# A change to a kernel

A Trainium2 kernel in Tile. Each change is traced through the code before it is run; then its result is given, and at the end why.

## The inputs

The reference program's inputs, by name, type and shape:

~~~text
x: float32 [4096, 256]
adj: int32 [4096, 4096]
L0_gnn_W1: float32 [8, 256, 32]
L0_gnn_a1: float32 [8, 64]
L0_gnn_W2: float32 [8, 256, 32]
L0_gnn_a2: float32 [8, 64]
L1_gnn_w_qkv: float32 [256, 768]
L1_gnn_w_proj: float32 [256, 256]
L1_gnn_b_proj: float32 [256]
L1_gnn_w1: float32 [256, 1024]
L1_gnn_b1: float32 [1024]
L1_gnn_w2: float32 [1024, 256]
L1_gnn_b2: float32 [256]
L1_gnn_g1: float32 [256]
L1_gnn_be1: float32 [256]
L1_gnn_g2: float32 [256]
L1_gnn_be2: float32 [256]
~~~

## The kernel

This version passes the check below. Parts that the changes do not touch are left out, as marked.

~~~python
from contextlib import ExitStack
import concourse.bass as bass
import concourse.tile as tile
from concourse import mybir
from concourse.masks import make_identity
from concourse._compat import with_exitstack
F32 = mybir.dt.float32
BF = mybir.dt.bfloat16
F16 = mybir.dt.float16
F8 = mybir.dt.float8e4
I32 = mybir.dt.int32
I8 = mybir.dt.int8
# ... lines 13 to 17 left out
PSUM = bass.MemoryType.PSUM
DRAM = bass.MemoryType.DRAM
P = 128
# ... lines 21 to 45 left out
):
    nc = tc.nc
    N, D = x.shape
    H, _, O = gat_w1.shape
    F = w1.shape[1]
    NT = N // P
# ... lines 52 to 54 left out
    NNB = N // NB
# ... lines 56 to 62 left out
    const = ctx.enter_context(tc.tile_pool(name="const", bufs=1))
# ... lines 64 to 72 left out
    ident_f = const.tile([P, P], F32, name="ident_f")
    make_identity(nc, ident_f)
# ... lines 75 to 87 left out
    with tc.tile_pool(name="ps_x", bufs=4, space=PSUM) as ps_x:
        for q in range(NT // 4):
# ... lines 90 to 93 left out
            for c in range(DC):
                pt = ps_x.tile([P, NB], F32, name="pt")
                for t in range(4):
                    nc.tensor.transpose(
                        pt[:, t * P : (t + 1) * P],
                        x_nat[:, 4 * q + t, c * P : (c + 1) * P],
                        ident_f,
                    )
                nc.vector.tensor_copy(feat_a[:, c, q * NB : (q + 1) * NB], pt)
# ... lines 103 to 105 left out
    def to_rows(dst, cols, k, ps_pool):
        for q in range(NT // 8):
            pr = ps_pool.tile([KR, 8, P], BF, name="pr", tag="turn")
# ... lines 109 to 111 left out
    def load_rows(pool, t, first):
        v = pool.tile([P, N], BF, name="v")
        if first:
# ... lines 115 to 121 left out
    def load_cols(pool, nb, outside):
        chunks = []
        for k in range(NMC):
# ... lines 125 to 127 left out
            chunks.append(b)
        return chunks
    def row_peaks(peak, t, v, score, ps_pool, pool):
        part = pool.tile([P, H, NNB], F32, name="part")
        for w in range(NNB):
            cols = slice(w * NB, (w + 1) * NB)
            for hp in range(H // 2):
                ps = ps_pool.tile([P, 2, NB], F32, name="ps_peak")
                for j in range(2):
                    nc.tensor.matmul(ps[:, j, :], ident, v[:, cols], start=True, stop=False)
                for j in range(2):
                    score(ps[:, j, :], 2 * hp + j, cols)
                nc.vector.tensor_reduce(part[:, 2 * hp : 2 * hp + 2, w], ps, AX.X, ALU.max)
# ... lines 141 to 161 left out
    def put_values(v_sb, t, ps):
        nc.scalar.copy(
            v_sb[:, t, :].rearrange("p (q b o) -> p q b o", b=3, o=O)[:, :, 0:3:2, :],
            ps.rearrange("p (q b o) -> p q b o", b=2, o=O),
# ... lines 166 to 171 left out
    def gat_layer(src_t, dst_t, w, a, first):
        with ExitStack() as layer:
# ... lines 174 to 200 left out
            with ExitStack() as scope:
                rows = scope.enter_context(tc.tile_pool(name="rows", bufs=3))
                work = scope.enter_context(tc.tile_pool(name="peak_work", bufs=2))
                once = scope.enter_context(tc.tile_pool(name="peak_once", bufs=1))
                ps_t = scope.enter_context(tc.tile_pool(name="ps_t", bufs=2, space=PSUM))
                ps_p = scope.enter_context(tc.tile_pool(name="ps_p", bufs=3, space=PSUM))
                peak = once.tile([P, NT, H], F32, name="peak")
                for t in range(NT):
                    pw = ps_t.tile([P, 2 * H], F32, name="pw", tag="turn")
# ... lines 210 to 226 left out
                def add_dst(ps, h, cols):
                    nc.tensor.matmul(
                        ps, select[:, h, :], dst_rows[:, cols], start=False, stop=True
                    )
                stage = None
                for t in range(NT):
                    v = load_rows(rows, t, first)
                    if first:
                        if t % 2 == 0:
                            stage = work.tile([P, NT, 2 * P], BF, name="stage")
                        for q in range(NT // 8):
                            pt = ps_t.tile([P, 8, P], BF, name="pv", tag="turn")
                            for m in range(8):
                                mt = 8 * q + m
                                nc.tensor.transpose(pt[:, m, :], v[:, mt * P : (mt + 1) * P], ident)
                            nc.scalar.copy(
                                stage[:, 8 * q : 8 * q + 8, t % 2 * P : (t % 2 + 1) * P], pt
# ... lines 244 to 260 left out
            ps_s = layer.enter_context(tc.tile_pool(name="ps_s", bufs=2, space=PSUM))
# ... lines 262 to 288 left out
            for nb in range(NNB):
# ... lines 290 to 295 left out
                for c in range(DC):
                    num = tail.tile([P, NB], F32, name="num")
                    den = tail.tile([P, NB], F32, name="den")
                    for hp in range(c * HC // 2, (c + 1) * HC // 2):
# ... lines 300 to 315 left out
                        for mt in range(NT):
                            ps = ps_s.tile([P, 2, NB], F32, name="ps")
                            e = work.tile([P, 2, NB], F32, name="e", bufs=4)
                            for j in range(2):
                                h = 2 * hp + j
                                nc.tensor.matmul(
                                    ps[:, j, :],
# ... lines 323 to 327 left out
                                nc.tensor.matmul(
                                    ps[:, j, :],
# ... lines 330 to 350 left out
                            nc.vector.tensor_tensor(e, e, ps, op=ALU.add)
# ... lines 352 to 444 left out
        for nb in range(NNB):
# ... lines 446 to 476 left out
    with ExitStack() as scope:
        rows = scope.enter_context(tc.tile_pool(name="t_rows", bufs=3))
# ... lines 479 to 481 left out
        ps_t = scope.enter_context(tc.tile_pool(name="t_ps_t", bufs=2, space=PSUM))
        peak = once.tile([P, NT, H], F32, name="t_peak")
        for t in range(NT):
            v = load_rows(rows, t, False)
            to_bias(v, ALU.is_equal)
            def add_qk(ps, h, cols):
                nc.tensor.matmul(
                    ps,
# ... lines 490 to 501 left out
    ps_s = ctx.enter_context(tc.tile_pool(name="t_ps_s", bufs=2, space=PSUM))
    ps_a = ctx.enter_context(tc.tile_pool(name="t_ps_a", bufs=2, space=PSUM))
    ps_m = ctx.enter_context(tc.tile_pool(name="t_ps_m", bufs=2, space=PSUM))
    for nb in range(NNB):
# ... lines 506 to 510 left out
        for c in range(DC):
            den = ln.tile([P, NB], F32, name="t_den", tag="dev")
            for hp in range(c * HC // 2, (c + 1) * HC // 2):
                av = ps_a.tile([P, NB], F32, name="av")
                for mt in range(NT):
                    ps = ps_s.tile([P, 2, NB], F32, name="ps")
                    for j in range(2):
                        nc.tensor.matmul(
                            ps[:, j, :],
# ... lines 520 to 524 left out
                    for j in range(2):
                        nc.tensor.matmul(
                            ps[:, j, :],
# ... lines 528 to 532 left out
                    for j in range(2):
                        h = 2 * hp + j
                        nc.tensor.matmul(
                            ps[:, j, :],
# ... lines 537 to 542 left out
                    nc.scalar.activation(e, ps, AF.Exp)
# ... lines 544 to 561 left out
        HB = NB // 2
        for u in range(2):
# ... lines 564 to 577 left out
            for t in range(HB // P):
# ... lines 579 to 589 left out
                for c in range(DC):
                    nc.tensor.matmul(
                        po[:, c * P : (c + 1) * P],
                        res[:, c, at : at + P],
                        ident_f,
# ... lines 595 to 630 left out
TILES = ((8, 8, 8, 8), (8, 8, 8, 8))
# ... lines 632 to 635 left out
        self.nc, self.blocks, self.tiles = nc, blocks, tiles
    def load(self, to, at, cols=slice(None)):
# ... lines 638 to 648 left out
def graph_attention(
# ... lines 650 to 657 left out
    rows_p,
    ident_f,
    handed,
):
    nc = tc.nc
    N = adj.shape[0]
    H, D, O = weights[0][0].shape
    DC = D // P
    NT = N // P
    NL = len(weights)
    STARTS = [block_starts(tiles) for tiles in TILES]
    BT = max(max(tiles) for tiles in TILES)
    W = BT * P
    HB = 512
    NW = W // HB
    G = 4
    PER = HB // P
    NG = NT // G
    V1 = O + 1
    VW = 2 * V1
    dram = ctx.enter_context(tc.tile_pool(name="g_dram", bufs=1, space=DRAM))
    s_d = [dram.tile([H, N], F32, name=f"s_d{l}") for l in range(NL)]
    keep = ctx.enter_context(tc.tile_pool(name="g_keep", bufs=1))
    some = ctx.enter_context(tc.tile_pool(name="g_some", bufs=2))
# ... lines 682 to 684 left out
    ep = ctx.enter_context(tc.tile_pool(name="g_ep", bufs=1))
    ps = ctx.enter_context(tc.tile_pool(name="g_ps", bufs=1, space=PSUM))
# ... lines 687 to 690 left out
    vst = [keep.tile([P, G, H, 2 * VW], F16, name=f"vst{q}") for q in range(NG)]
    def turn_bank(shape, dtype):
        return ps.tile(shape, dtype, name="turn", tag="turn", bufs=2)
    def banks_of(order):
        left = list(order)
        def bank():
            k = left.pop(0)
            if k is None:
                return turn_bank([P, 512], F32)
            return ps.tile([P, 512], F32, name=f"bank{k}")
# ... lines 701 to 706 left out
    pt = turn_bank([P, HB], F32)
    nc.tensor.matmul(pt[:, 0:2], once, tiny, start=True, stop=True)
    nc.vector.tensor_scalar(checks.column(), pt[:, 0:1], 2.0**-20, None, op0=ALU.is_equal)
    bits = keep.tile([P, P], F16, name="g_bits")
    seen = keep.tile([P, 3], F32, name="g_seen")
    for at, pattern in ((0, 0x38), (32, 0x8000), (64, 0x3880), (96, 0x80)):
        nc.vector.memset(bits[at : at + 32].bitcast(U16), pattern)
    pt = turn_bank([P, P], F16)
    nc.tensor.transpose(pt, bits, ident_h)
    for k, pattern in enumerate((0x38, 0x8000, 0x3880)):
        nc.vector.tensor_scalar(
            seen[:, k : k + 1], pt[:, 32 * k : 32 * k + 1].bitcast(U16), float(pattern), None,
# ... lines 719 to 723 left out
    def mask_load(nb, c, i, r=None):
        if r is None:
            r = rows_p.tile([P, 2, G * P], I32, name="g_adj", bufs=3)
        at = STARTS[0][nb] * P + i * 2 * P
        nc.sync.dma_start(
            r,
            adj[at : at + 2 * P, c * G * P : (c + 1) * G * P].rearrange("(k r) m -> k r m", r=2),
        )
        loaded[nb, c, i] = r
    def mask_clip(nb, c, i, load=True):
        v = rows_p.tile([P, G * P, 2], F8, name="adj_8", bufs=5)
        nc.vector.tensor_scalar(
            v.rearrange("p m r -> p r m"),
            loaded.pop((nb, c, i)),
            1.0,
            -(2.0**-30),
            op0=ALU.min,
            op1=ALU.max,
            saturate=False,
        )
        clipped[nb, c, i] = v.rearrange("p m r -> p (m r)").bitcast(F16)
        if load:
            load_ahead(1)
    turned = {}
    def turn_out(nb, c, i):
        if i == 0:
            pool, name = (mask_p, "mask") if nb == 0 else (stage_p, "stage")
            built[nb, c] = pool.tile([P, NW, G, HB], F8, name=name)
            if nb == 0:
                masks.setdefault((0, 0), []).append(built[nb, c])
        v = clipped.pop((nb, c, i))
        pt = turn_bank([P, G, P], F16)
        for m in range(G):
            nc.tensor.transpose(pt[:, m, :], v[:, m * P : (m + 1) * P], ident_h)
        turned[nb, c, i] = pt
    def turn_in(nb, c, i):
        pt = turned.pop((nb, c, i))
        to = built[nb, c][:, i // 2].bitcast(U16)
        nc.scalar.activation(to[:, :, i % 2 * P : (i % 2 + 1) * P], pt.bitcast(U16), AF.Copy)
        if i % 2 == 1:
            w = STARTS[0][nb] // PER + i // 2
            nc.sync.dma_start(
                mask_d[w][c], built[nb, c][:, i // 2].rearrange("p g n -> p (g n)").bitcast(U8)
            )
    def mask_turn(nb, c, i):
        turn_out(nb, c, i)
        turn_in(nb, c, i)
    def mask_fetch(l, nb, c):
        b = mask_p.tile([P, NW, G, HB], F8, name="mask")
        first = STARTS[l][nb] // PER
        for i in range(NW):
            nc.sync.dma_start(
                b[:, i].rearrange("p g n -> p (g n)").bitcast(U8), mask_d[first + i][c]
            )
        masks.setdefault((l, nb), []).append(b)
# ... lines 779 to 782 left out
    def weights_load(l):
# ... lines 784 to 789 left out
        L.w_ext = keep.tile([P, DC, D + 2 * H], F32, name="g_w_ext")
        for c in range(DC):
            nc.sync.dma_start(
                L.w_ext[:, c, 0:D].rearrange("p (h o) -> p h o", o=O),
                w[:, c * P : (c + 1) * P, :].rearrange("h p o -> p h o"),
            )
        L.terms = keep.tile([P, 2, NT, H], F32, name=f"g_terms{l}")
        L.negd = L.terms[:, 1]
        L.r = keep.tile([P, NT, H], F32, name=f"g_r{l}")
        L.tops = keep.tile([P, NT], F32, name=f"g_tops{l}")
        L.ft = {}
        layers.append(L)
    def weights_steps(l):
        L = layers[l]
        values_ = L.w_ext[:, :, 0:D]
        terms = L.w_ext[:, :, D:].rearrange("p c (k h) -> p c k h", k=2)
        held = {}
        def step_times(k):
            wa = some.tile([P, H, 2, V1], F32, name="g_prod").rearrange("p h i v -> p (h i v)")
            held[k] = wa[:, : DC * D].rearrange("p (c h o) -> p c h o", c=DC, o=O)
            nc.vector.tensor_tensor(
                held[k],
                values_.rearrange("p c (h o) -> p c h o", o=O),
                L.a_sb[:, :, k, :].unsqueeze(1).to_broadcast([P, DC, H, O]),
                op=ALU.mult,
            )
        def step_sums(k):
            nc.vector.tensor_reduce(terms[:, :, k, :], held.pop(k), AX.X, ALU.add)
        def step_ends():
            nc.vector.tensor_scalar(terms[:, :, 1, :], terms[:, :, 1, :], -1.0, None, op0=ALU.mult)
            nc.vector.tensor_scalar(values_, values_, UP, None, op0=ALU.mult)
        steps = []
        for k in range(2):
            steps += [lambda k=k: step_times(k), lambda k=k: step_sums(k)]
        return steps + [step_ends]
    def rows_ahead(l, q, width=D):
        if q < NG:
            r = coming_rows[l, q] = rows_p.tile([P, G, D], F32, name="g_rows")
            rows[l].load(r[:, :, :width], G * q, slice(0, width))
    def preparation(l, q, bank, first=False):
        L = layers[l]
        held = {}
        def features_out(c):
            if c == 0:
                L.ft[q] = stage_p.tile([P, DC, HB], F32, name="g_ft", tag="stage")
            pt = held["f", c] = bank()
            for t in range(G):
                nc.tensor.transpose(
                    pt[:, t * P : (t + 1) * P], coming_rows[l, q][:, t, c * P : (c + 1) * P], ident_f
                )
            if c == DC - 1:
                del coming_rows[l, q]
                if (l > 0 or q > 1) and (l == 0 or q + 1 < NG - 2):
                    rows_ahead(l, q + 1)
        def features_in(c):
            nc.scalar.copy(L.ft[q][:, c, :], held.pop(("f", c)))
        def values_out(t):
            pv = held["v", t] = bank()
            for c in range(DC):
                nc.tensor.matmul(
                    pv[:, : D + 2 * H],
                    L.ft[q][:, c, t * P : (t + 1) * P],
                    L.w_ext[:, c, :],
                    start=(c == 0),
                    stop=(c == DC - 1),
                )
        def values_in(t):
            at = G * q + t
            pv = held.pop(("v", t))
            big = some.tile([P, 2, H], F32, name="g_big", bufs=4)
            for i, scale in enumerate((-1.0, -LRELU)):
                nc.scalar.activation(big[:, i, :], pv[:, D + H : D + 2 * H], AF.Exp, scale=scale)
            nc.scalar.activation(L.r[:, at, :], pv[:, D : D + H], AF.Exp, scale=LRELU - 1.0)
            nc.scalar.copy(
                L.terms[:, :, at, :], pv[:, D : D + 2 * H].rearrange("p (k h) -> p k h", k=2)
            )
            nc.vector.tensor_reduce(
                L.tops[:, at : at + 1], pv[:, :D], AX.X, ALU.max, apply_absolute_value=True
            )
            if l == 0 and q != 1:
# ... lines 870 to 875 stand in the diff
            nc.vector.tensor_tensor(
                prod[:, :, :, :O],
                pv[:, :D].rearrange("p (h o) -> p h o", o=O).unsqueeze(2).to_broadcast([P, H, 2, O]),
# ... lines 879 to 892 stand in the diff
            nc.gpsimd.tensor_tensor(halves[:, :, 1, :], part, halves[:, :, 0, :], op=ALU.subtract)
        def term_rows_out():
            pr = held["r"] = bank()[: G * H, :P]
            nc.tensor.transpose(
                pr, L.terms[:, 0, G * q : G * (q + 1)].rearrange("p t h -> p (t h)"), ident_f
            )
        def term_rows_in():
            sr = some.tile([G * H, P], F32, name="g_sr", bufs=1)
            nc.scalar.copy(sr, held.pop("r"))
            for t in range(G):
                at = (G * q + t) * P
                nc.sync.dma_start(s_d[l][:, at : at + P], sr[t * H : (t + 1) * H])
        features = [(lambda c=c: features_out(c), lambda c=c: features_in(c)) for c in range(DC)]
        values = [(lambda t=t: values_out(t), lambda t=t: values_in(t)) for t in range(G)]
        splits = [lambda t=t: split(t) for t in range(G)]
        return features, values, splits, (term_rows_out, term_rows_in)
    def check_values(l):
        L = layers[l]
        for values_, bound in (
            (L.tops, VALUE_MAX * UP),
            (L.negd, DST_MAX),
            (L.r.rearrange("p t h -> p (t h)"), R_MAX),
        ):
            checks.below(some, values_, bound)
    later = []
    def take(n):
        return [step for _ in range(min(n, len(later))) for step in later.pop(0)]
    def s_spread(q, j, bank):
        L = layers[0]
        pt = bank()
        for c in range(DC):
            nc.tensor.matmul(
                pt,
                L.w_ext[:, c, D + j : D + j + 1].to_broadcast([P, P]),
                L.ft[q][:, c, :],
                start=(c == 0),
                stop=(c == DC - 1),
            )
        nc.scalar.copy(s_of[0, 0, 0][:, j, q * HB : (q + 1) * HB], pt)
    def s_fetch(l, nb, p):
        s_b = s_p.tile([P, 2, W], F32, name="s_b")
        first, n = STARTS[l][nb] * P, TILES[l][nb] * P
        for j in range(2):
            row = s_d[l][2 * p + j : 2 * p + j + 1, first : first + n]
            nc.sync.dma_start(s_b[:, j, :n], spread(row, [[0, P], [1, n]]))
# ... lines 938 to 949 stand in the diff
            mt = g * G + k
            for j in heads:
                to = t8[:, j, :, k, :]
                s = s_b[:, j, :].rearrange("p (w n) -> p w n", n=HB)
                negd = L.negd[:, mt, 2 * p + j : 2 * p + j + 1]
                if (j == 1 or mt in more) and not (i == 0 and k < 2):
                    nc.scalar.activation(to.bitcast(I8), s, AF.Sign, bias=negd, scale=-1.0)
                else:
                    nc.vector.tensor_scalar(
                        to, s, negd, -1.0, op0=ALU.is_ge, op1=ALU.mult, saturate=False
                    )
        def mask():
            both = t8.rearrange("p j w g n -> p j (w g n)").bitcast(I32)
            m32 = masks[l, nb][g].rearrange("p w g n -> p (w g n)").bitcast(I32)
            for j, u in enumerate(u8.get(i, ())):
                nc.vector.scalar_tensor_tensor(
                    u.rearrange("p w g n -> p (w g n)").bitcast(I32),
                    t8[:, j].rearrange("p w g n -> p (w g n)").bitcast(I32),
                    -1, m32, op0=ALU.bitwise_xor, op1=ALU.bitwise_and,
                )
            nc.vector.scalar_tensor_tensor(
                both, m32.unsqueeze(1).to_broadcast(list(both.shape)), SIGNS, both,
                op0=ALU.bitwise_or, op1=ALU.bitwise_and,
            )
        if i == 0:
            return [lambda k=k, j=j: step(k, (j,)) for j in range(2) for k in range(G)] + [mask]
        return [lambda k=k: step(k) for k in range(G)] + [mask]
    def pair_end(l, nb, p, ev):
        L = layers[l]
        n = TILES[l][nb]
        first = STARTS[l][nb]
        at = slice(first, first + n)
        cols = slice(2 * p * O, (2 * p + 2) * O)
        held = {}
        keeps = l + 1 < NL and first + n == NT and p + 1 == H // 2
        wide = [P, n, 2, V1]
        sums = ev[:, : 2 * n]
        by_head = sums.rearrange("p (t j) v -> p t j v", j=2)
        rest = by_head[:, :, :, VW:]
        def block(name, last):
            return ep.tile([P, BT, 2, last], F32, name=name)[:, :n]
        def step_load():
            held["x"] = block("e_x", O)
            rows[l].load(held["x"].rearrange("p t j o -> p t (j o)"), first, cols)
        def step_add():
            nc.vector.tensor_tensor(
                sums[:, :, :VW], sums[:, :, :VW], sums[:, :, VW:], op=ALU.add
            )
            held["y"], held["ex"] = rest[:, :, :, :V1], rest[:, :, :, V1 : V1 + O]
        def step_scale():
            nc.vector.tensor_tensor(
                held["y"],
                by_head[:, :, :, V1:VW],
                L.r[:, at, 2 * p : 2 * p + 2].unsqueeze(3).to_broadcast(wide),
                op=ALU.mult,
            )
        def step_subtract():
            y = held["y"]
            nc.vector.tensor_tensor(y, y, by_head[:, :, :, :V1], op=ALU.subtract)
        def step_invert():
            y = held["y"]
            checks.above(ep, y[:, :, :, O].rearrange("p t j -> p (t j)"), GAT_DEN_MIN)
            held["inv"] = ep.tile([P, BT, 2], F32, name="e_inv")[:, :n]
            nc.vector.reciprocal(held["inv"], y[:, :, :, O])
        def step_divide():
            z = held["z"] = held["y"][:, :, :, :O]
            nc.vector.tensor_tensor(
                z, z, held["inv"].unsqueeze(3).to_broadcast([P, n, 2, O]), op=ALU.mult
            )
        def step_exp():
            nc.scalar.activation(held["ex"], held["z"], AF.Exp)
        def step_below():
            ex = held["ex"]
            nc.vector.tensor_scalar(ex, ex, 1.0, -1.0, op0=ALU.min, op1=ALU.add)
        def step_above():
            ex = held["ex"]
            nc.vector.scalar_tensor_tensor(ex, held["z"], 0.0, ex, op0=ALU.max, op1=ALU.add)
        def step_out_and_keep():
            x, ex = held["x"], held["ex"]
            for k in range(n // G):
                to = coming_rows[l + 1, first // G + k][:, :, cols]
                nc.vector.tensor_tensor(
                    to.rearrange("p t (j o) -> p t j o", j=2),
                    x[:, k * G : (k + 1) * G], ex[:, k * G : (k + 1) * G], op=ALU.add,
                )
                nc.sync.dma_start(
                    rows[l + 1].blocks[nb][k * G * P : (k + 1) * G * P, cols].rearrange(
                        "(t p) d -> p t d", p=P
                    ),
                    to,
                )
        def step_out():
            x = held["x"]
            nc.vector.tensor_tensor(x, x, held["ex"], op=ALU.add)
            nc.sync.dma_start(
                rows[l + 1].blocks[nb][:, cols].rearrange("(t p) d -> p t d", p=P),
                x.rearrange("p t j o -> p t (j o)"),
            )
        later.extend([
            [step_load, step_add], [step_scale], [step_subtract], [step_invert, step_divide],
            [step_exp], [step_below, step_above],
            [step_out_and_keep if keeps else step_out],
        ])
    groups = [
        (l, nb, p, g)
        for l in range(NL)
        for nb in range(len(TILES[l]))
        for p in range(H // 2)
        for g in range(NG)
    ]
    per_block = H // 2 * NG
    turns = {}
    own = [(0, c, k) for c in range(NG) for k in range(2 * NW)]
    for c in range(2, NG):
        turns[c - 2] = own[2 * NW * c : 2 * NW * (c + 1)]
    for nb in range(1, len(TILES[0])):
        units = [(nb, c, k) for c in range(NG) for k in range(2 * NW)]
        since = max(NG - 2, (nb - 1) * per_block - 4)
        until = nb * per_block - 4
        for u, unit in enumerate(units):
            turns.setdefault(since + u * (until - since) // len(units), []).append(unit)
    coming = own[: 2 * 2 * NW] + [u for i in sorted(turns) for u in turns[i]]
    prepared = {i: (0, i + 2) for i in range(NG - 2)}
    for l in range(1, NL):
        start = l * len(TILES[0]) * per_block
        for q in range(NG):
            prepared[start + q + (-6 if q < NG - 2 else -3)] = (l, q)
    s_of = {}
    s8, u8 = {}, {}
    def following(l, nb):
        if nb + 1 < len(TILES[l]):
            return l, nb + 1
        return (l + 1, 0) if l + 1 < NL else None
    def load_ahead(n):
        for _ in range(min(n, len(coming))):
            mask_load(*coming.pop(0))
    def fetches(i):
        l, nb, p, g = groups[i]
        if g == 2:
            nxt = (l, nb, p + 1) if p + 1 < H // 2 else (l, nb + 1, 0)
            if nxt[1] < len(TILES[l]):
                s_of[nxt] = s_fetch(*nxt)
        if g == 5 and l + 1 < NL and nb + 1 == len(TILES[l]) and p + 1 == H // 2:
            s_of[l + 1, 0, 0] = s_fetch(l + 1, 0, 0)
        if p + 1 == H // 2 and following(l, nb):
            for c in ((0, 1), (), (2,), (3,), (4,), (5,), (6,), (7,))[g]:
                mask_fetch(*following(l, nb), c)
    def begin():
        weights_load(0)
        rows_ahead(0, 0)
        rows_ahead(0, 1)
        units = own[: 2 * 2 * NW]
        del coming[: len(units)]
        for k, u in enumerate(units):
            place = None
            if 3 <= k < 7:
                place = mask_p.tile([P, 2, G * P], I32, name="mask")
            elif k == 7:
                place = t_p.tile([P, 2, G * P], I32, name="t8")
            mask_load(*u, place)
        def clip(k):
            mask_clip(*units[k], load=False)
        def turn(k):
            mask_turn(*units[k])
        def both(use):
            use[0]()
# ... lines 1116 to 1126 stand in the diff
            step()
        rows_ahead(0, 2)
        clip(0)
        for k in range(4):
# ... lines 1131 to 1170 stand in the diff
    with tc.manual_schedule(engines=ordered | {mybir.EngineType.SP}):
        begin()
    for i, (l, nb, p, g) in enumerate(groups):
        if l + 1 < NL and nb == 1 and p == 0 and g == NG - 1:
            weights_load(l + 1)
        fetches(i)
        side = []
        def beside(steps, since, until):
            for k, step in enumerate(steps):
                side.append((since + (until - since) * (k + 0.5) / len(steps), step))
        made = prepared.get(i)
        if i + 1 in prepared and prepared[i + 1][0] > 0 and prepared[i + 1][1] == 0:
            rows_ahead(*prepared[i + 1])
        if l > 0 and (nb, p, g) == (0, 0, 0):
            for q in (NG - 2, NG - 1):
                rows_ahead(l, q, D - 2 * O)
        turning = list(turns.get(i, ()))
        if made:
            features, values, splits, term_rows = preparation(
                *made, lambda: turn_bank([P, 512], F32)
# ... lines 1191 to 1201 stand in the diff
                side.append(((k + 0.5) * slot, use[0]))
                side.append(((k + 0.5 + delay) * slot, use[1]))
                if use in values:
                    side.append(((k + 2.0 + delay) * slot, splits[values.index(use)]))
            if made[1] == NG - 1:
                side.append((0.99, lambda: check_values(made[0])))
        if i + 2 < len(groups):
            steps = compare(i + 2)
            beside(steps[:-1], 0.3 if made else 0.0, 0.95)
            beside(steps[-1:], 0.96, 1.0)
        if l + 1 < NL and nb == 1 and p == 1 and g < 5:
            if g == 0:
                coming_weights = weights_steps(l + 1)
            beside([coming_weights.pop(0)], 0.3, 0.6)
        if i >= len(groups) - NG:
            mine = [step for at, step in handed if at == g]
            beside([lambda step=step: step(lambda: turn_bank([P, HB], F32)) for step in mine], 0.0, 0.9)
        beside([lambda u=u: mask_turn(*u) for u in turning], 0.0, 0.9)
        clips = turns.get(i + 2, ()) if i >= NG - 2 else turns.get(i + 1, ())
        if i == NG - 2:
            clips = turns.get(i + 1, []) + clips
        beside([lambda u=u: mask_clip(*u) for u in clips], 0.1, 1.0)
        beside(take(4 if l > 0 and nb == 0 and p == 0 else 1), 0.1, 1.0)
        side.sort(key=lambda step: step[0])
        t8, others = s8.pop(i), u8.pop(i, None)
        tiles = TILES[l][nb]
        if g == 0:
            banks = -(-2 * tiles // 3)
            acc = [ps.tile([P, 512], F32, name=f"bank{k}") for k in range(banks)]
            place = []
            for n in range(tiles):
                spots = [divmod(2 * n + j, 3) for j in range(2)]
                place.append([(k, r * 2 * VW) for k, r in spots])
            until = [max(n for n in range(tiles) for k, _ in place[n] if k == b) for b in range(banks)]
            opened = set()
        if g == NG - 1:
            ev = ep.tile([P, 2 * BT, 2 * VW], F32, name="ev_broad")
        for n in range(tiles):
            w, at = n // PER, slice(n % PER * P, (n % PER + 1) * P)
            for m in range(G):
                s_of_m = [t8[:, j, w, m, at] for j in range(2)]
                heads = vst[g][:, m, 2 * p : 2 * p + 2]
                under = heads.rearrange("p j (k v) -> p j k v", k=2)[:, :, :, V1:]
                mask_of_m = masks[l, nb][g][:, w, m, at]
                todo = [
                    (k, acc[k][:, o : o + 2 * VW], s_of_m[j], heads[:, j])
                    for j, (k, o) in enumerate(place[n])
                ]
                (k_0, o_0), (k_1, _) = place[n]
                if others:
                    todo = []
                    for j, (k, o) in enumerate(place[n]):
                        to = acc[k][:, o : o + 2 * VW].rearrange("p (k v) -> p k v", k=2)
                        over = heads[:, j].rearrange("p (k v) -> p k v", k=2)[:, :, :V1]
                        todo.append((k, to[:, :, :V1], s_of_m[j], over))
                        todo.append((k, to[:, :, V1:], others[j][:, w, m, at], under[:, j]))
                elif k_0 == k_1:
                    to = acc[k_0][:, o_0 : o_0 + 4 * VW].rearrange(
                        "p (j k v) -> p j k v", j=2, k=2
                    )
                    todo.append((k_0, to[:, :, :, V1:], mask_of_m, under))
                else:
                    for j, (k, o) in enumerate(place[n]):
                        to = acc[k][:, o : o + 2 * VW].rearrange("p (k v) -> p k v", k=2)
                        todo.append((k, to[:, :, V1:], mask_of_m, under[:, j]))
                for at_, (k, to, left, right) in enumerate(todo):
                    last = g == NG - 1 and m == G - 1 and until[k] == n
                    last = last and all(k != other[0] for other in todo[at_ + 1 :])
                    nc.tensor.matmul(to, left, right, start=k not in opened, stop=last)
                    opened.add(k)
                while side and side[0][0] * tiles * G < n * G + m + 1 and not (
                    n == tiles - 1 and m == G - 1
                ):
                    side.pop(0)[1]()
            if g == NG - 1:
                for k in range(banks):
                    if until[k] == n:
                        a, b = 3 * k, min(3 * k + 3, 2 * tiles)
                        nc.scalar.copy(
                            ev[:, a:b].rearrange("p s v -> p (s v)"),
                            acc[k][:, : (b - a) * 2 * VW],
                        )
            while side and n == tiles - 1:
                side.pop(0)[1]()
        if g == NG - 1:
            pair_end(l, nb, p, ev)
    for step in take(len(later)):
        step()
DEN_MIN = 1e-20
DEN_MAX = 1e20
class Norms:
# ... lines 1293 to 1326 left out
    def normed(self, res, xs, both, tiles=None):
# ... lines 1328 to 1340 left out
    def turned(self, hn, c, res, pt, which):
        nc = self.nc
        for t in range(res.shape[1]):
            nc.tensor.transpose(
                pt[:, t * P : (t + 1) * P], res[:, t, c * P : (c + 1) * P], self.ident
            )
        nc.scalar.activation(
            hn[:, c, :],
            pt,
# ... lines 1350 to 1353 left out
class Ahead:
    def __init__(self, nc, norms, rows, stage_p, rows_p, w_qkv):
        self.nc, self.norms, self.rows = nc, norms, rows
        self.stage_p, self.rows_p, self.w_qkv = stage_p, rows_p, w_qkv
        self.D = w_qkv.shape[0]
        self.xs, self.hn, self.held = {}, {}, {}
    def weights(self, bank=None):
        self.norms.load()
        self.w = []
        for c in range(self.D // P):
            self.w.append(self.rows_p.tile([P, self.w_qkv.shape[1]], F32, name="g_adj", bufs=3))
            self.nc.sync.dma_start(self.w[c], self.w_qkv[c * P : (c + 1) * P, :])
    def load(self, nb, pool=None):
        if pool is None:
            name, bufs = ("g_rows", 2) if nb < 2 else ("g_adj", 3)
            self.xs[nb] = self.rows_p.tile([P, 4, self.D], F32, name=name, bufs=bufs)
# ... lines 1370 to 1373 left out
        self.held[nb] = self.norms.moments(self.xs[nb])
    def normed(self, nb):
        self.norms.normed(self.xs[nb], self.xs[nb], self.held.pop(nb))
    def turned(self, nb, c, pt):
        if c == 0:
            self.hn[nb] = self.stage_p.tile([P, self.D // P, 512], F32, name="g_ft", tag="stage")
        self.norms.turned(self.hn[nb], c, self.xs[nb], pt, 1)
    def steps(self):
# ... lines 1382 to 1396 left out
        all_.append((6, lambda: roots(0, 1)))
# ... lines 1398 to 1400 left out
        all_ = [(at, lambda bank, step=step: step()) for at, step in all_]
# ... lines 1402 to 1404 left out
def unshifted_transformer(
    ctx: ExitStack,
    tc: tile.TileContext,
    ahead,
# ... lines 1409 to 1419 left out
):
# ... lines 1421 to 1425 left out
    NT = N // P
    NB = 512
    NNB = N // NB
# ... lines 1429 to 1431 left out
    O = P // HC
# ... lines 1433 to 1456 left out
    with ExitStack() as scope:
        vals = scope.enter_context(tc.tile_pool(name="u_vals", bufs=1))
        k_st = [
            pool.tile([P, HC, N], F16, name=f"u_k{c}") for c, pool in enumerate((slab_p, vals))
# ... lines 1461 to 1463 left out
        def stack(to, i, order, cols, c, heads):
            for a, kind in enumerate(order):
                if kind is None:
                    continue
                first = half_d[i, kind, c, 0:1, cols]
                nc.sync.dma_start(
                    to[a * O : (a + 1) * O],
                    spread(first, [[N, O], [O * N, heads], [1, NB]]),
# ... lines 1472 to 1476 left out
        def load_chunk(nb, k):
# ... lines 1478 to 1482 left out
            block_tiles[nb][1].append(b)
        with ExitStack() as qkv:
            hv = qkv.enter_context(tc.tile_pool(name="u_hv", bufs=3))
            ps_q = qkv.enter_context(tc.tile_pool(name="u_ps_q", bufs=8, space=PSUM))
            u_x = qkv.enter_context(tc.tile_pool(name="u_x", bufs=5))
            wq_sb = ahead.w
            qkv.enter_context(tc.manual_schedule(engines={mybir.EngineType.SP}))
            for nb in range(3, 6):
                ahead.load(nb, u_x)
            for nb in range(NNB):
                cols = slice(nb * NB, (nb + 1) * NB)
                hn = ahead.hn.pop(nb)
                if nb == 1:
                    for later_nb in range(6, NNB):
                        ahead.load(later_nb, u_x)
                if nb + 1 < NNB:
                    for c in range(DC):
                        ahead.turned(nb + 1, c, ps_q.tile([P, NB], F32, name="misc"))
                if 2 < nb + 2 < NNB:
                    ahead.moments(nb + 2)
                    if nb + 3 == NNB:
                        nc.scalar.activation(rooted, ahead.held[nb + 2][:, 0, 1:2], AF.Exp)
                    ahead.normed(nb + 2)
# ... lines 1506 to 1555 left out
        ps_s = scope.enter_context(tc.tile_pool(name="u_ps_s", bufs=3, space=PSUM))
# ... lines 1557 to 1559 left out
        def weights(nb, c, mt, u):
            q_st, chunks = block_tiles[nb]
            mask = chunks[mt // MC][:, mt % MC, :].unsqueeze(1).to_broadcast([P, 2, NB])
            ps = ps_s.tile([P, 2, NB], F32, name="u_ps")
            for j in range(2):
                h = c * HC + 2 * u + j
                for r in range(HC):
                    at = mt * P + r * O
                    nc.tensor.matmul(
                        ps[r * O : (r + 1) * O, j, :],
# ... lines 1570 to 1574 left out
            nc.scalar.activation(ps, ps, AF.Exp, scale=SCALE)
            e = work.tile([P, 2, NB], F32, name="u_e")
            nc.vector.scalar_tensor_tensor(e, mask, 0.0, ps, op0=ALU.not_equal, op1=ALU.mult)
# ... lines 1578 to 1580 left out
        def four(to, lefts, es, part, first, last):
            at = slice(part * NB // PARTS, (part + 1) * NB // PARTS)
            for j in range(HC):
                nc.tensor.matmul(
# ... lines 1585 to 1587 left out
                    start=first and part == 0,
# ... lines 1589 to 1651 left out
        units = [(nb, c, mt) for nb in range(NNB) for c in range(DC) for mt in range(NT)]
        es_of = {}
        both_of = {}
        waiting = []
        def ready(step, i, es):
            waiting.extend(
                [lambda part=part: step(*units[i], es, part) for part in range(PARTS)]
# ... lines 1659 to 1661 left out
        for i in range(len(units) + 5):
            for u in range(HC // 2):
                if i < len(units):
                    nb, c, mt = units[i]
# ... lines 1666 to 1669 left out
                    if u == 0 and units[i] == (NNB - 1, DC - 1, 4):
                        load_early()
                    es_of.setdefault(i, []).append(weights(*units[i], u))
                    if i % 2 == 1 and not alone(mt):
                        both = work.tile([P, 2, NB], F32, name="u_both", bufs=6)
                        nc.gpsimd.tensor_tensor(both, es_of[i - 1][u], es_of[i][u], op=ALU.add)
                        both_of.setdefault(i, []).append(both)
                if u == 0 and 0 <= i - 2 < len(units):
                    ready(weigh, i - 2, es_of[i - 2])
                if u == 1 and i - 4 in both_of:
                    ready(total, i - 4, both_of.pop(i - 4))
                if u == 1 and 0 <= i - 2 < len(units) and alone(units[i - 2][2]):
                    ready(total, i - 2, es_of[i - 2])
                count = AFTER[i % 2 * 2 + u] + (len(waiting) > 3 * PARTS)
                for _ in range(min(count, len(waiting))):
                    waiting.pop(0)()
            for k, unit in enumerate(((NNB - 1, DC - 1, NT // 2 - 1), units[-1])):
                if i < len(units) and units[i] == unit:
# ... lines 1688 to 1692 left out
            if i == len(units) - 1:
                nc.scalar.activation(rooted, norms.eps, AF.Sqrt)
            if i % 2 == 0 and later:
                later.pop(0)()
        assert not waiting
        while later:
            later.pop(0)()
    with ExitStack() as scope:
# ... lines 1701 to 1744 left out
        for nb in range(NNB):
            if nb == 2:
                check_dens()
            res, res_n = ready.pop(0)
            more = nb + 1 < NNB
# ... lines 1750 to 1763 left out
            if nb + 2 < NNB:
                ready.append(projected(*coming))
                if nb + 3 < NNB:
                    coming = rows_of(nb + 3)
            if more:
# ... lines 1769 to 1806 left out
):
# ... lines 1808 to 1811 left out
    with ExitStack() as scope:
        dram = scope.enter_context(tc.tile_pool(name="layers_d", bufs=1, space=DRAM))
        rows = [Rows(nc, [x], [N // P])]
        for l, tiles in enumerate(TILES):
            blocks = [
                dram.tile([n * P, D], F32, name=f"rows{l}_{i}") for i, n in enumerate(tiles)
            ]
            rows.append(Rows(nc, blocks, tiles))
# ... lines 1820 to 1822 left out
        some = scope.enter_context(tc.tile_pool(name="checks_p", bufs=1))
# ... lines 1824 to 1829 left out
        stage_p = pools.enter_context(tc.tile_pool(name="g_stage", bufs=2, side="right"))
        rows_p = pools.enter_context(tc.tile_pool(name="g_rows", bufs=2, side="right"))
        ahead = Ahead(nc, norms, rows[2], stage_p, rows_p, w_qkv)
        weights = [(gat_w1, gat_a1), (gat_w2, gat_a2)]
        graph_attention(
            tc, adj, rows, mask_d, weights, checks, stage_p, rows_p, ident, ahead.steps()
        )
        unshifted_transformer(
            tc, ahead, rows[2], mask_d, w_proj, b_proj, w1, w2, b2, out, checks, norms, pools
        )
        held = some.tile([P, 1], F32, name="held")
# ... lines 1841 to 1859 left out
def kernel(**inputs):
# ... lines 1861 to 1867 left out
    for name in _INS:
        a = _np.ascontiguousarray(inputs[name])
        arrays[f"in_{name}_dram"] = a
        args.append(
            nc.dram_tensor(
# ... lines 1873 to 1875 left out
    for i, (shape, dtype) in enumerate(_OUTS):
        dt = _mybir.dt.from_np(_np.dtype(dtype))
        args.append(nc.dram_tensor(f"out_{i}_dram", shape, dt, kind="ExternalOutput").ap())
# ... lines 1879 to 1883 left out
~~~

## The check

Each version is built for the chip and then run in the instruction-level simulator with its race detector on. The run must end, and the outputs must be finite and agree with the reference within bounds. A version can fail by a data race, a semaphore race, a deadlock, NaN or inf, wrong values, a read of memory that it has not written, or a refusal by the build. The simulator fills memory that was never written with NaN and refuses most reads of bytes that still belong to an earlier tile. Tile gives a tile its slot at its first write; tiles of one tag take their slots in the order in which the code first writes them, while other ready work may be reordered; a deadlock over slots is found when the kernel is built.

## Change 1, to the kernel above

~~~diff
--- before.py
+++ after.py
@@ -870,6 +870,8 @@
                 if t == 0:
                     held["prods"] = ep.tile([P, G, H, 2, V1], F32, name="ev_broad")
                 prod = held[t] = held["prods"][:, t]
+            elif l > 0 and t % 2 == 0:
+                prod = held[t] = rows_p.tile([P, H, 2, V1], F32, name="g_adj", bufs=3)
             else:
                 prod = held[t] = some.tile([P, H, 2, V1], F32, name="g_prod")
             by_head = big.rearrange("p i h -> p h i").unsqueeze(3)
@@ -879,14 +881,14 @@
                 by_head.to_broadcast([P, H, 2, O]),
                 op=ALU.mult,
             )
-            if first:
+            if first or l > 0:
                 nc.scalar.mul(prod[:, :, :, O:], by_head, UP)
             else:
                 nc.vector.tensor_scalar(prod[:, :, :, O:], by_head, UP, None, op0=ALU.mult)
         def split(t):
             part = held.pop(t).rearrange("p h i v -> p h (i v)")
             halves = vst[q][:, t].rearrange("p h (k v) -> p h k v", k=2)
-            if first or t % 2 == 1:
+            if first or l > 0 or t % 2 == 1:
                 nc.scalar.copy(halves[:, :, 0, :], part)
             else:
                 nc.vector.tensor_copy(halves[:, :, 0, :], part)
@@ -938,12 +940,15 @@
         return s_b
     def apart(i):
         l, nb, p, g = groups[i]
-        return l > 0 and i < len(groups) - NG and g in ((6,), (1, 6))[p % 2]
+        free = (l > 0 and nb + p > 0) or (nb + 1 == len(TILES[l]) and p + 1 < H // 2)
+        return g == 6 and free and i < len(groups) - NG
     def compare(i):
         l, nb, p, g = groups[i]
         L, s_b = layers[l], s_of[l, nb, p]
         t8 = s8[i] = t_p.tile([P, 2, NW, G, HB], F8, name="t8")
-        more = (7, 11, 15, 23, 27, 31) if l == 0 else (3, 7, 11, 15, 19, 23, 27)
+        more = (7, 11, 15, 23, 27, 31)
+        if l > 0 or (nb + 1 == len(TILES[l]) and p + 1 < H // 2):
+            more = (3, 7, 11, 15, 19, 23, 27)
         if apart(i):
             u8[i] = [rows_p.tile([P, NW, G, HB], F8, name="g_adj", bufs=3) for j in range(2)]
         def step(k, heads=range(2)):
@@ -1116,11 +1121,11 @@
             use[1]()
         (f_0, v_0, part_0, row_0), (f_1, v_1, part_1, row_1) = (
             preparation(0, q, banks_of(order), True)
-            for q, order in ((0, (0, 1, 4, 5, 0, 1, 2)), (1, (2, 3, None, None, 4, 5, 3)))
+            for q, order in ((0, (0, 1, 4, 5, 0, 1, None)), (1, (2, 3, 4, 5, 2, 3, None)))
         )
-        pt = turn_bank([P, 512], F32)
+        warm = ps.tile([P, 512], F32, name="bank5")
         for _ in range(12):
-            nc.tensor.matmul(pt[:, :P], ident_f, ident_f, start=True, stop=True)
+            nc.tensor.matmul(warm[:, :P], ident_f, ident_f, start=True, stop=True)
         for use in f_0 + f_1:
             both(use)
         for step in weights_steps(0):
@@ -1131,40 +1136,40 @@
             both(v_0[k])
             if k > 0:
                 part_0[k - 1]()
-            if k in (1, 2):
                 clip(k)
-        clip(3)
         part_0[3]()
-        for k in range(4):
-            turn(k)
+        clip(4)
         s_of[0, 0, 0] = s_p.tile([P, 2, W], F32, name="s_b")
         s_bank = banks_of((2, 3, 0, 1))
         for j in range(2):
             for q in range(2):
                 s_spread(q, j, s_bank)
-        for k in range(4, len(units)):
-            clip(k)
         load_ahead(3)
         ahead = turns[0]
         comparing = compare(0)
+        for step in comparing[:G]:
+            step()
+        for k in range(4):
+            turn(k)
+        clip(5)
+        for step in comparing[G:]:
+            step()
         for use in v_1:
             use[0]()
-        for step in comparing[:G]:
-            step()
-        for step in comparing[G:]:
-            step()
-        for k in range(4):
-            v_1[k][1]()
-            if k > 0:
-                part_1[k - 1]()
+        for k in range(6, 8):
+            clip(k)
+        for use in v_1:
+            use[1]()
+        for k in range(4, 8):
+            turn(k)
         both(row_0)
         both(row_1)
-        part_1[3]()
-        for k in range(4, len(units)):
-            turn(k)
-            mask_clip(*ahead[k - 4])
-        for step in compare(1):
+        for k, step in enumerate(compare(1)):
             step()
+            if k < 4:
+                part_1[k]()
+        for u in ahead:
+            mask_clip(*u)
     ev = acc = None
     ordered = {mybir.EngineType.PE, mybir.EngineType.Activation, mybir.EngineType.DVE}
     ctx.enter_context(tc.manual_schedule(engines=ordered))
@@ -1191,11 +1196,13 @@
             )
             uses = list(features)
             delay = 0.3 if turning else 0.6
-            for t in range(G):
-                if turning:
-                    u = turning.pop(0)
-                    uses.append((lambda u=u: turn_out(*u), lambda u=u: turn_in(*u)))
+            ordered_turns = iter(
+                [(lambda u=u: turn_out(*u), lambda u=u: turn_in(*u)) for u in turning]
+            )
+            for t, n in enumerate((1, 0, 1, 2)):
+                uses += [next(ordered_turns) for _ in range(n if turning else 0)]
                 uses.append(values[t])
+            turning = []
             uses.append(term_rows)
             slot = 0.9 / len(uses)
             for k, use in enumerate(uses):
~~~

### Trace

1. Hunks in order.
   - `values_in`: for `l > 0` and even `t`, `prod` comes from tag `g_adj` (`rows_p`, bufs=3) instead of `g_prod`.
   - `values_in`/`split`: for `l > 0` the UP columns and the fp16 copy go to ScalarE.
   - `apart`/`more`: the last block of layer 0 now takes `u8` tiles from `g_adj`; `more` grows there.
   - `begin`, banks: bank orders change, and the warm-up matmuls write `bank5` instead of a `turn` bank.
   - `begin`, order: clips, turns, compares, `v_1` and `part_1` are rearranged.
   - Main loop: mask turns are interleaved by counts `(1, 0, 1, 2)`.

2. Constants. `TILES` gives four blocks of 8 tiles per layer, so N = 4096, NT = 32, W = 1024, NW = 2, NG = 8. The 8 `units` are (0, c, k) for c in 0..1 and k in 0..3. Banks per group: ceil(16/3) = 6 (`bank0` to `bank5`), plus `turn` with bufs=2, eight in all. `pair_end` and `place` imply H/2 pairs; the value of H is not needed for the order in `begin`.

3. `prod` in `g_adj` for layer 1: can it collide with `u8` or with adjacency loads? Taking H = 8, per_block = 32 and `start` = 128, so layer 1's preparations sit at i = 122 to 127 and 131 to 132. Turns end by 3·32−4 = 92, hence no adjacency load remains. `u8` of the last layer-0 block is used at i = 102, 110 and 118, made two groups before. The next is i = 142, made at 140. These windows are disjoint. A `prod` takes 8·2·33·4 = 2112 bytes, below the tag's 4096. The first-written order on that tag is also the code order. No conflict shows.

4. New engines for `prod` and the copy: `nc.scalar.mul(prod[:, :, :, O:], by_head, UP)` reads SBUF fp32 and writes SBUF, and `nc.scalar.copy(halves…)` does the same. Both forms already exist under `first`, and ScalarE reads and writes SBUF by the Trainium skill's PSUM and SBUF tables. Legal.

5. Bank orders. `preparation(0, 0)` calls `bank()` twice for features, four times for values and once for term rows: 0, 1 | 4, 5, 0, 1 | turn. For q = 1: 2, 3 | 4, 5, 2, 3 | turn. Warm-up writes `bank5`, then `v_0[1]` takes it; both are TensorE writes, and the Trainium skill's PSUM page says matmuls complete in program order. `s_bank` takes 2, 3, 0, 1 after `f_1` and `v_0[2..3]` were read. The four `v_1` outs then need 4 and 5 (read in `v_0[0..1]`) and 2 and 3 (copied in `s_spread`). Every earlier reader stands before them in program order, so no bank cycle arises here.

6. Clips against `adj_8` with bufs=5. `clip(0)`, then `clip(1)` to `clip(3)` in the loop (the remaining line falls under `if k > 0`), then `clip(4)`: five tiles. `turn(0)` to `turn(3)` release four before `clip(5)`; 5, 6 and 7 bring the live count to four. `turn(4)` to `turn(7)` empty it, and the four clips of `ahead` follow. The order of tiles works.

7. `t8`: unit 7 was loaded into a `t8` tile, and now `compare(0)` writes its tile before `clip(7)` reads unit 7. Does that need the same slot? The bufs of `t_p` is in left-out lines. `clip(7)` does stand before `compare(1)`; only two tiles are live at `compare(0)`. The unseen number is not guessed at.

8. Masks: `comparing[G:]` holds the j = 1 steps and `mask()`, which reads `masks[0, 0][0]`, appended and filled by `turn(0)` to `turn(3)` just before. `compare(1)` reads `masks[0, 0][1]`, filled by `turn(4)` to `turn(7)`, also before. `negd` for mt 4 to 7 is written by the `v_1` ins before `compare(1)`. Each read has its writer.

9. The new `v_1` order:
   `for use in v_1: use[1]()` runs `values_in(0)` to `values_in(3)` with no split between them. The splits now come in the `compare(1)` loop: `if k < 4: part_1[k]()`. Question: where do four live `prod` tiles live?
   For q = 1 and l = 0, `if l == 0 and q != 1:` is false, and `elif l > 0 and t % 2 == 0` is false. The tile is `some.tile([P, H, 2, V1], F32, name="g_prod")`. `some` is `tc.tile_pool(name="g_some", bufs=2)` and this call passes no `bufs`. So there are two slots.

10. Hand run. Earlier `g_prod` tiles are those of `step_times(0)` and `step_times(1)`; `step_sums` reads both before, so both slots are free.
    - t = 0: DVE `tensor_tensor` writes prod0, taking slot A. ScalarE `mul` fills its tail (`first` is true).
    - t = 1: prod1 takes slot B.
    - t = 2: the DVE `tensor_tensor` into prod2 needs a slot. Slot A is released only when every accessor of prod0 is done. Those include `split(0)`: `nc.scalar.copy(halves[:, :, 0, :], part)` and the GpSimd subtract, which reads `part` and the copy's result.
    - `split(0)` is `part_1[0]`, written after `values_in(3)`, `turn(4..7)`, both row steps and the first step of `compare(1)`.

11. Can the scheduler pull `split(0)` forward? `begin()` runs under `tc.manual_schedule(engines=ordered | {…SP})` with PE, Activation and DVE in `ordered`. ScalarE thus keeps written order: the `mul` into prod2 stands ahead of the `split(0)` copy, and that `mul` needs prod2's slot. DVE stops at the prod2 `tensor_tensor`. GpSimd is not in the set, but its subtract depends on the ScalarE copy. So prod2 waits on the copy, and the copy stands behind the `mul` into prod2: a cycle with no other way out.

12. The removed order agrees with this count: `v_1[k][1]()` then `part_1[k - 1]()` put split(0) after in(1) and before in(2), keeping at most two tiles live. For `v_0`, q = 0 uses the single `ev_broad` tile and is unaffected. `g_big` has bufs=4, so the four ins alone fit there.

13. Main-loop interleave: counts 1 + 0 + 1 + 2 = 4 must match `turning`. For i = 0 to 5, `turns[i]` holds the 4 units of c = i + 2, and the later blocks start at max(6, …), so `next(ordered_turns)` never runs dry. For layer 1 `turning` is empty and n becomes 0. This closes.

14. Weighing: the `g_prod` cycle occurs on every schedule, as both engines involved are order-bound, and it is a slot deadlock that is found when the kernel is built, before any simulated instruction. No other place showed a fault. The forecast is a deadlock at `values_in(2)` of the q = 1 preparation.

Verdict before the run: it deadlocks (chance of passing: 4 in 100).

### Result

The version deadlocked.

~~~text
DeadlockException: Deadlock detected!
Tile g_rows_767 (needed by I-768, InstDMACopy from kernel.py::642) is waiting for a slot of tag 'g_rows' (without tag= or offset=, a tile's tag is its name) of pool 'g_rows' (bufs=2); all of that tag's slots are held by g_rows_242, g_rows_530.
Tile e_x_3359 (needed by I-3360, InstDMACopy from kernel.py::642) is waiting for a slot of tag 'e_x' (without tag= or offset=, a tile's tag is its name) of pool 'g_ep' (bufs=1); all of that tag's slots are held by e_x_2265.
Tile g_w_ext_6439 (needed by I-6440, InstDMACopy from kernel.py::792) is waiting for a slot of tag 'g_w_ext' (without tag= or offset=, a tile's tag is its name) of pool 'g_keep' (bufs=1); all of that tag's slots are held by g_w_ext_169.
Tile turn_435 (needed by I-436, InstMatmult from kernel.py::757) is waiting for a slot of tag 'turn' (without tag= or offset=, a tile's tag is its name) of pool 'g_ps' (bufs=2); all of that tag's slots are held by turn_422, turn_428.
Tile g_prod_409 (needed by I-411, InstActivation from kernel.py::885) is waiting for a slot of tag 'g_prod' (without tag= or offset=, a tile's tag is its name) of pool 'g_some' (bufs=2); all of that tag's slots are held by g_prod_391, g_prod_400.
If the tiles on a line above must be live at the same time, raise bufs= for their tag or give some of them another tag.
  line 1886, in kernel: with _tile.TileContext(nc) as tc:
~~~

## Trying a fix

Steps 9 to 11 found it. The fault's own line is g_prod_409, prod2 of q = 1, wanted by I-411, the `nc.scalar.mul`; g_prod_391 and g_prod_400 are prod0 and prod1, awaiting their splits. Two splits must precede their successors' ins; the other two can stay in `compare(1)`.

~~~diff
--- before.py
+++ after.py
@@ -1159,6 +1159,8 @@
         for k in range(6, 8):
             clip(k)
-        for use in v_1:
-            use[1]()
+        for k in range(4):
+            if k > 1:
+                part_1[k - 2]()
+            v_1[k][1]()
         for k in range(4, 8):
             turn(k)
@@ -1167,6 +1169,6 @@
         for k, step in enumerate(compare(1)):
             step()
-            if k < 4:
-                part_1[k]()
+            if k < 2:
+                part_1[k + 2]()
         for u in ahead:
             mask_clip(*u)
~~~

With the patch, split(0) stands before in(2) and split(1) before in(3), so `g_prod` never needs more than its two slots. Splits 2 and 3 remain beside the first two compare steps, and each part is still split once. No tile or byte is added. The turn, g_rows, e_x and g_w_ext lines look like work queued behind the block. The main risk is a hidden race or wrong value in the other hunks, or a slot count in a left-out line. Chance of passing: 87 in 100.

The patched version passed the check.

The patched version passed, which confirms that two splits placed between the ins end the deadlock; it was not run on a chip. The patch cures the fault for the check. It gives up a part of the regrouping: splits 0 and 1 stand among the `values_in` calls again, while splits 2 and 3 stay beside `compare(1)`. Another place to mend is the tag `g_prod`, with `bufs=4` in both calls that use it (`step_times` and `values_in`), if the space allows it; this was not tried. No hunk was tested alone.

## Why change 1 failed

The rule comes from the code and the message: all slots of a tag are held, and the work that releases one stands, on an engine kept in written order, behind an instruction that waits for that slot. Here that engine is ScalarE, with the `mul` into prod2 ahead of the copy of split(0). Before the change, `v_1[k][1]()` followed by `part_1[k - 1]()` left at most two tiles live.

On a chip. The build stops while the instructions are being ordered, so no program exists and nothing reaches a chip.

The trace in hindsight. The verdict before the run was right. Steps 9 to 11 decided it, and step 12 rightly named the order that protected the earlier kernel. The message names the ScalarE `mul` as the waiter for the slot; step 11's DVE stop at the `tensor_tensor` is not shown separately. Step 3 took H = 8 and step 5 two feature chunks, and step 7 left the bufs of `t_p` open. The patched version's pass settles that the remaining order of clips, turns, `t8` and banks builds and passes the simulator.

To carry over. When a change moves consumers such as `split` after a batch of producers on engines kept in written order, count the tiles live per tag against `bufs`, and, where the count exceeds them, check that no release which the next tile needs stands behind an instruction that waits for that tile's slot on such an engine, or depends on work that does.
